# A change to a kernel

A Trainium2 kernel in raw Bass. Each change is traced through the code before it is run; then its result is given, and at the end why.

## The inputs

From the reference program:

~~~python
kernel_name = 'mk_xattn_seq_d1_seqx_r2_fdf5a8'
~~~

The reference program's inputs, by name, type and shape:

~~~text
x: float32 [2, 2048, 512]
ctx_1024: float32 [2, 77, 512]
mask_BxSxS2_bk0: bool [2, 2048, 77]
L0_xattn_qn_w: float32 [512]
L0_xattn_qn_b: float32 [512]
L0_xattn_cn_w: float32 [512]
L0_xattn_cn_b: float32 [512]
L0_xattn_n2_w: float32 [512]
L0_xattn_n2_b: float32 [512]
L0_xattn_q_w: float32 [512, 512]
L0_xattn_kv_w: float32 [512, 1024]
L0_xattn_proj_w: float32 [512, 512]
L0_xattn_proj_b: float32 [512]
L0_xattn_fc1_w: float32 [512, 2048]
L0_xattn_fc1_b: float32 [2048]
L0_xattn_fc2_w: float32 [2048, 512]
L0_xattn_fc2_b: float32 [512]
~~~

## The kernel

This version passes the check below. Parts that the changes do not touch are left out, as marked.

~~~python
import concourse.bass as bass
from concourse import mybir
F32 = mybir.dt.float32
F32R = mybir.dt.float32r
U8 = mybir.dt.uint8
ALU = mybir.AluOpType
ACT = mybir.ActivationFunctionType
AX = mybir.AxisListType
P = 128
EPS = 1e-5
FLT_MAX = 3.4028234663852886e38
HI, LO = 0, 1
# ... lines 13 to 16 left out
    def plus(self, d):
        return Unit(self.q + (self.u + d) // 2, (self.u + d) % 2)
    def slot(self):
        return (self.q % 2) * 2 + self.u
class Count:
    def __init__(self, nc, name, per, start=0):
        self.sem, self.per, self.start = nc.alloc_semaphore(name), per, start
    def after(self, unit, i):
        return unit.q * (2 * self.per) + (unit.u * self.per + self.start + i + 1)
    def wait(self, eng, unit, i):
        value = self.after(unit, i)
        if isinstance(value, int) and value <= self.start:
            return
        eng.wait_ge(self.sem, value)
def build_block(nc, x, ctx, mask, qn_w, qn_b, cn_w, cn_b, n2_w, n2_b, q_w, kv_w, proj_w, proj_b,
                fc1_w, fc1_b, fc2_w, fc2_b, out):
    B, N, C = x.shape
    M = ctx.shape[1]
    HID = fc1_w.shape[1]
    H = 16
    D = C // H
    SCALE = D ** -0.5
    KT = C // P
    HG = P // D
    GM = HG * M
    UT = 2
    UN = UT * P
    NU = B * N // UN
    NC = -(-GM // P)
    CH0 = [c * (GM - P) // (NC - 1) for c in range(NC)]
    CH0[-1] = GM - P
    SB = 512
    ST = SB // P
    NS = B * N // SB
    JT = HID // P
# ... lines 52 to 58 left out
    fc1_v = fc1_w.rearrange("(k p) (j n) -> j p k n", p=P, n=P)
    fc2_v = fc2_w.rearrange("(j p) n -> j p n", p=P)
    base = 16512
    top = [base]
    def at(name, shape, dt, offset=None):
        size = 1 if dt is U8 else 4
        for s in shape[1:]:
            size *= s
        if offset is None:
            offset = top[0]
            top[0] += (size + 31) // 32 * 32
# ... lines 70 to 76 stand in the diff
    region1 = top[0]
    wq = [at(f"wq{s}", [P, KT, C], F32R) for s in "hl"]
    kbd = [at(f"kbd{s}", [P, B, KT, GM], F32R) for s in "hl"]
# ... lines 80 to 82 left out
    wp = [at(f"wp{s}", [P, KT, C], F32R) for s in "hl"]
    vbd = [at(f"vbd{s}", [P, B, KT * NC, P], F32R) for s in "hl"]
    S = at("S", [P, 2, UT, H * M], F32)
    PT = [at(f"PT{s}", [P, 2, NC, UN], F32R) for s in "hl"]
# ... lines 87 to 96 left out
    kvw = at("kvw", [P, KT, 2 * C], F32)
    qraw = at("qraw", [P, KT, C], F32)
    praw = at("praw", [P, KT, C], F32)
    cx = at("cx", [P, B, C], F32)
    cxT = at("cxT", [P, KT, B, M], F32)
# ... lines 102 to 111 left out
    w1raw = at("w1raw", [P, 2, KT, P], F32)
    w2raw = at("w2raw", [P, 2, C], F32)
    hhat = at("hhat", [P, C], F32)
    fc2b = at("fc2b", [P, C], F32)
# ... lines 116 to 120 left out
    hve = at("hve", [P, 1], F32)
    hrs = at("hrs", [P, 1], F32)
# ... lines 123 to 129 left out
    w1 = at("w1", [P, JT, 2, KT, P], F32R)
# ... lines 131 to 134 left out
    assert top[0] <= region2 and max(end0, end2) <= 229344, (top[0], region2, end0, end2)
    x2 = [x2_0, x2_1]
    hT = [hT_0, hT_1]
# ... lines 138 to 144 stand in the diff
                                                      ("rows", "ctx", "kw", "vw", "qw", "pw", "projb"))
    d_vbd = [sem("d_vbd0"), sem("d_vbd1")]
    d_x = [sem("d_x0"), sem("d_x1")]
    d_mask = [sem("d_mask0"), sem("d_mask1")]
    d_x2st = sem("d_x2st")
    p_ident, p_half, p_zero, p_crs = (sem(f"p_{n}") for n in ("ident", "half", "zero", "crs"))
    t_cols, v_cols, v_cve, v_ctx, t_ctxT, v_ctxT = (sem(n) for n in
                                                    ("t_cols", "v_cols", "v_cve", "v_ctx", "t_ctxT", "v_ctxT"))
    t_keys, a_keys, v_keys, t_vals, a_vals, v_vals = (sem(n) for n in
                                                      ("t_keys", "a_keys", "v_keys", "t_vals", "a_vals", "v_vals"))
    t_qbias, v_qbias, v_wscale, a_wq, v_wq, a_wp, v_wp = (sem(n) for n in ("t_qbias", "v_qbias", "v_wscale", "a_wq",
                                                                           "v_wq", "a_wp", "v_wp"))
    def count(name, per, start=0):
        return Count(nc, name, per, start)
    t_scores = count("t_scores", UT * KT)
    v_scores = count("v_scores", UT * KT, 2)
# ... lines 161 to 177 left out
    v_q = count("v_q", UT, 2)
    v_bn, v_mv, v_veps = count("v_bn", UT), count("v_mv", UT), count("v_veps", 1)
    p_rstd = count("p_rstd", 1)
    v_xhat = count("v_xhat", UT)
    p_projb = count("p_projb", UT)
    p_neg = count("p_neg", 1)
    counts1 = [v_scores, t_probT, v_probT, t_av, t_proj, v_res, t_q, v_q]
    d_w1 = [sem("d_w1_0"), sem("d_w1_1")]
# ... lines 186 to 195 stand in the diff
    v_glo = count("v_glo", JT)
    t_fc2 = count("t_fc2", JT * ST)
    v_out = count("v_out", ST)
    p_fc2b = count("p_fc2b", ST)
    def f32(ap):
        return ap.bitcast(F32)
    def units(lo, hi, eng, body):
        with eng.Fori(lo // 2, hi // 2) as q:
            for u in range(2):
                body(Unit(q, u))
# ... lines 206 to 218 stand in the diff
        step(static(0), first=True)
        with eng.Fori(0, (NS - 2) // 2) as i:
            step(Unit(i, 1))
            step(Unit(i + 1, 0))
        step(static(NS - 1), last=True)
    last_unit = static(NU - 1)
    s_chain = sem("v_chain")
# ... lines 226 to 233 stand in the diff
        def load_x(n):
            sp.dma_start(xr[:, bass.ds(n.slot(), 1), :, :],
                         x_v[n.u][:, bass.ds(n.q, 1), :, :]).then_inc(d_x[n.u], 16)
# ... lines 237 to 253 stand in the diff
            own = 0 if c == 0 else CH0[c - 1] + P
            r0, r1 = max(h * M, own), min((h + 1) * M, CH0[c] + P)
            if r0 < r1:
                sp.dma_start(
                    f32(vbd[part][r0 - CH0[c]:r1 - CH0[c], b, :, :]).rearrange("p (g c) n -> p g c n", c=NC)[
# ... lines 259 to 264 stand in the diff
        def step(k, more=True):
            v_res.wait(sp, k, UT - 1)
            sp.dma_start(x2_units[k.u][:, bass.ds(k.q, 1), :, :],
                         xr[:, bass.ds(k.slot(), 1), :, :]).then_inc(d_x2st, 16)
            if more:
                sp.wait_ge(d_x2st, k.q * 32 + (k.u * 16 + 16))
# ... lines 271 to 286 stand in the diff
        def store_out(s):
            v_out.wait(sp, s, ST - 1)
# ... lines 289 to 310 stand in the diff
            for s in (Unit(i, 1), Unit(i + 1, 0)):
                store_out(s)
                load_x2(s.plus(2))
# ... lines 314 to 316 left out
        for t in range(ST):
            v_out.wait(sp, static(NS - 1), t)
            sp.dma_start(out_blocks[:, NS - 1, t, :], x2[(NS - 1) % 2][:, t, :]).then_inc(d_out, 16)
        sp.wait_ge(d_out, 16 * (NS - 1 + ST))
    def gpsimd_program(pool):
# ... lines 322 to 325 left out
                           pattern=[[-1, P]], channel_multiplier=1).then_inc(p_ident, 1)
        pool.wait_ge(p_half, 1)
        def power(dst, src, n):
# ... lines 329 to 341 stand in the diff
            if front:
                may_negate(k.plus(2))
            if back:
                add_projb(0)
            if front:
                negative(k.plus(2))
            if back:
                add_projb(1)
            if scores:
                n = k.plus(1)
                v_max.wait(pool, n, 1)
                v = S[:, n.u, 1, :].rearrange("p (h m) -> p h m", h=H)
                pool.tensor_tensor(v, v, nmax[:, n.u, 1, :].unsqueeze(2).to_broadcast([P, H, M]),
                                   ALU.add).then_inc(p_less.sem, 1)
            if norm:
                n = k.plus(3)
# ... lines 358 to 367 stand in the diff
                    v_rsum.wait(pool, n, i)
# ... lines 369 to 403 stand in the diff
            for h2 in range(2):
                for h in range(HG):
                    r = slice(h * D, (h + 1) * D)
                    i = act.activation(kbd[HI][r, :, 2 * h2:2 * h2 + 2, h * M:(h + 1) * M].rearrange("p b g m -> p g b m"),
                                       bank[4 + h2][r, 0:4 * M].rearrange("p (g b m) -> p g b m", g=2, b=B), ACT.Copy)
            i.then_inc(a_keys, 1)
        def values_hi():
            act.wait_ge(t_vals, 1)
# ... lines 412 to 420 stand in the diff
                t_q.wait(act, f.plus(-1), UT - 1)
                act.activation(xT[HI][:, :, t * P:(t + 1) * P], bA[t][:, :].rearrange("p (k n) -> p k n", k=KT),
                               ACT.Copy).then_inc(a_xT.sem, 1)
            def q_hi(h):
                t_q.wait(act, f, h)
                for m in (2 * h, 2 * h + 1):
                    i = act.activation(qT[HI][:, m, :], bA[h][:, (m % 2) * UN:(m % 2 + 1) * UN], ACT.Identity,
                                       bias=qbias[:, m:m + 1])
# ... lines 429 to 438 left out
            def av_hi(g_):
# ... lines 440 to 442 left out
                act.activation(aT[HI][:, g_, :], bV[g_ % 2][:, 0:UN], ACT.Copy).then_inc(a_av.sem, 1)
# ... lines 444 to 456 left out
            if front:
                x_hi(0)
# ... lines 459 to 513 stand in the diff
                t_proj.wait(act, last_unit, UT - 1)
# ... lines 515 to 543 stand in the diff
        i.then_inc(s_chain, 1)
        dve.wait_ge(s_chain, 1)
        for b in range(B):
            i = dve.bn_aggr(cmv[0:M, b, :], cbn[0:M, b, :])
        i.then_inc(s_chain, 1)
        dve.wait_ge(s_chain, 2)
        dve.tensor_scalar(cve[0:M, :], cmv[0:M, :, 1], EPS, None, ALU.add).then_inc(v_cve, 1)
        dve.wait_ge(t_cols, 1)
        dve.tensor_copy(cols[:, :], bank[7][:, 0:40]).then_inc(v_cols, 1)
        dve.wait_ge(v_cols, 1)
        dve.tensor_scalar(wscale[:, :], cols[:, QNW:QNW + KT], SCALE, None, ALU.mult).then_inc(v_wscale, 1)
        dve.wait_ge(p_crs, 1)
        for b in range(B):
# ... lines 557 to 577 stand in the diff
                for h in range(HG):
                    r = slice(h * D, (h + 1) * D)
                    i = dve.tensor_tensor(*(kbd[part][r, :, 2 * h2:2 * h2 + 2, h * M:(h + 1) * M].rearrange(
                        "p b g m -> p g b m") if part == LO else
                        bank[4 + h2][r, 0:4 * M].rearrange("p (g b m) -> p g b m", g=2, b=B) for part in (LO, HI)),
                        f32(kbd[HI][r, :, 2 * h2:2 * h2 + 2, h * M:(h + 1) * M]).rearrange("p b g m -> p g b m"),
                        ALU.subtract)
            i.then_inc(v_keys, 1)
        def values_lo():
            dve.wait_ge(a_vals, 1)
# ... lines 588 to 596 stand in the diff
                if i == 0:
                    p_neg.wait(dve, s, 0)
                    t_probT.wait(dve, s.plus(-2), KT * UT - 1)
                t_scores.wait(dve, s, i)
                dve.tensor_tensor(S[:, s.u, t, g_ * GM:(g_ + 1) * GM].rearrange("p (h m) -> p h m", h=HG),
                                  bS[i % 2][:, 0:GM].rearrange("p (h m) -> p h m", h=HG),
                                  negm[:, s.u, t, :].unsqueeze(1).to_broadcast([P, HG, M]),
                                  ALU.add).then_inc(v_scores.sem, 1)
            def maximum(t):
                v_scores.wait(dve, s, (t + 1) * KT - 1)
                dve.tensor_reduce(nmax[:, s.u, t, :], S[:, s.u, t, :].rearrange("p (h m) -> p h m", h=H), AX.X,
                                  ALU.max, negate=True).then_inc(v_max.sem, 1)
            def x_lo(t):
                a_xT.wait(dve, f, t)
                v = slice(t * P, (t + 1) * P)
                dve.tensor_tensor(xT[LO][:, :, v], bA[t][:, :].rearrange("p (k n) -> p k n", k=KT),
                                  f32(xT[HI][:, :, v]), ALU.subtract).then_inc(v_xT.sem, 1)
# ... lines 614 to 632 left out
            def exp_sum():
                a_exp.wait(dve, s, 0)
                dve.tensor_reduce(esum[:, s.u, 1, :], S[:, s.u, 1, :].rearrange("p (h m) -> p h m", h=H), AX.X,
                                  ALU.add).then_inc(v_esum.sem, 1)
# ... lines 637 to 642 left out
            def stats():
                dve.wait_ge(d_x[n.u], n.q * 16 + 16)
                for t in range(UT):
                    dve.bn_stats(bnst[:, t, :], xr[:, bass.ds(n.slot(), 1), t, :]).then_inc(v_bn.sem, 1)
            def variance():
# ... lines 648 to 650 left out
                dve.tensor_scalar(veps[:, :], mv[:, :, 1], EPS, None, ALU.add).then_inc(v_veps.sem, 1)
            def normed():
                p_rstd.wait(dve, n, 0)
                for t in range(UT):
                    t_xT.wait(dve, n.plus(-1), t)
                    dve.tensor_scalar(xhat[:, t:t + 1, :], xr[:, bass.ds(n.slot(), 1), t, :], mv[:, t, 0:1],
                                      rstd[:, t:t + 1], ALU.subtract, ALU.mult).then_inc(v_xhat.sem, 1)
            def residual(t):
                t_proj.wait(dve, b, t)
# ... lines 660 to 719 stand in the diff
                q_lo(1)
# ... lines 721 to 749 stand in the diff
                              ALU.subtract).then_inc(v_w2, 1)
        def h_stats(n, t):
            if t == 0:
                dve.wait_ge(d_x2[n.u], n.q * 16 + 16)
            dve.bn_stats(hbn[:, :], x2[n.u][:, t, :]).then_inc(v_hbn.sem, 1)
        def h_variance(n, t):
            dve.bn_aggr(hmv[:, :], hbn[:, :]).then_inc(v_hmv.sem, 1)
            v_hmv.wait(dve, n, t)
            dve.tensor_scalar(hve[:, :], hmv[:, 1:2], EPS, None, ALU.add).then_inc(v_hve.sem, 1)
        def h_normed(n, t):
            p_hrs.wait(dve, n, t)
            t_hT.wait(dve, n, t - 1)
            dve.tensor_scalar(hhat[:, :], x2[n.u][:, t, :], hmv[:, 0:1], hrs[:, 0:1], ALU.subtract,
                              ALU.mult).then_inc(v_hhat.sem, 1)
        def h_norm(n, t):
            h_stats(n, t)
            v_hbn.wait(dve, n, t)
            h_variance(n, t)
            h_normed(n, t)
# ... lines 769 to 776 stand in the diff
                t_fc2.wait(dve, n, (JT - 1) * ST + t)
# ... lines 778 to 786 stand in the diff
                dve.tensor_copy(gT[HI][:, j % 4, :], g[:, :]).then_inc(v_ghi.sem, 1)
                norming = not last and j in NORMS
                if norming:
                    h_stats(s.plus(1), NORMS.index(j))
                    v_hbn.wait(dve, s.plus(1), NORMS.index(j))
# ... lines 792 to 800 stand in the diff
                if not last and j - 2 in NORMS:
                    h_lo(s.plus(1), NORMS.index(j - 2))
                if norming:
                    h_variance(s.plus(1), NORMS.index(j))
# ... lines 805 to 809 left out
    def tensor_program(pe):
        pe.wait_ge(d_rows, 16 * 7)
        pe.wait_ge(p_ident, 2)
        pe.transpose(bank[7][:, 0:40], rows[:, :], ident[0:40, 0:40]).then_inc(t_cols, 1)
        pe.wait_ge(v_ctx, 1)
        for b in range(B):
            for k in range(KT):
                i = pe.transpose(bank[2 + b][:, k * M:(k + 1) * M], cx[0:M, b, k * P:(k + 1) * P], ident[0:M, 0:M])
        i.then_inc(t_ctxT, 1)
        def q_bias():
            pe.wait_ge(v_cols, 1)
# ... lines 821 to 831 stand in the diff
                    i = pe.matmul(bank[4 + g_ // 2][:, (g_ % 2) * B * M:(g_ % 2 + 1) * B * M],
# ... lines 833 to 848 stand in the diff
                if i == 0:
                    v_q.wait(pe, s, UT - 1)
                v_scores.wait(pe, s, i - 2)
                for n, (w, d) in enumerate(PRODUCTS):
                    mm = pe.matmul(bS[i % 2][:, 0:GM], qT[d][:, g_, t * P:(t + 1) * P], kbd[w][:, s.u, g_, :],
                                   start=(n == 0), stop=(n == 2))
                mm.then_inc(t_scores.sem, 1)
# ... lines 856 to 861 stand in the diff
            def q(m):
                if m == 0:
                    v_xT.wait(pe, f, UT - 1)
                n = 0
                for c in range(KT):
                    for w, d in PRODUCTS:
                        mm = pe.matmul(bA[m // 2][:, (m % 2) * UN:(m % 2 + 1) * UN], wq[w][:, c, m * P:(m + 1) * P],
                                       xT[d][:, c, :], start=(n == 0), stop=(n == 3 * KT - 1))
                        n += 1
                if m % 2:
                    mm.then_inc(t_q.sem, 1)
            def prob_T(g_):
                for t in range(UT):
# ... lines 875 to 878 left out
                    for c in range(NC):
                        r = g_ * GM + CH0[c]
                        mm = pe.transpose(bT[i % 2][:, c * P:(c + 1) * P], S[:, b.u, t, r:r + P], ident[:, :])
                    mm.then_inc(t_probT.sem, 1)
            def av(g_):
# ... lines 884 to 889 left out
                for c in range(NC):
                    for w, d in PRODUCTS:
                        mm = pe.matmul(bV[g_ % 2][:, 0:UN], vbd[w][:, b.u, g_ * NC + c, :], PT[d][:, g_ % 2, c, :],
                                       start=(n == 0), stop=(n == 3 * NC - 1))
                        n += 1
                mm.then_inc(t_av.sem, 1)
            def proj(t):
                n = 0
                for c in range(KT):
                    if t == 0 and c in (0, KT - 1):
                        v_av.wait(pe, b, KT - 2 + (c > 0))
                    for w, d in PRODUCTS:
                        mm = pe.matmul(bV[t][:, :], aT[d][:, c, t * P:(t + 1) * P], wp[w][:, c, :],
# ... lines 903 to 912 stand in the diff
                for g_ in range(KT):
# ... lines 914 to 922 stand in the diff
                score(1, 0)
# ... lines 924 to 991 stand in the diff
                n = 0
                for c in range(KT):
                    for w, d in PRODUCTS:
                        mm = pe.matmul(bF[j % 2][:, :], w1[:, j, w, c, :], hT[s.u][d][:, c, :],
                                       start=(n == 0), stop=(n == 3 * KT - 1))
                        n += 1
                mm.then_inc(t_fc1.sem, 1)
            def fc2(n, j):
                if first:
                    pe.wait_ge(v_w2, j + 1)
                v_glo.wait(pe, n, j)
                for t in range(ST):
                    if j == 0:
                        v_out.wait(pe, n.plus(-1), t)
                    for i, (w, d) in enumerate(PRODUCTS):
                        mm = pe.matmul(bC[t][:, :], gT[d][:, j % 4, t * P:(t + 1) * P], w2[:, j, w, :],
                                       start=(j == 0 and i == 0), stop=(j == JT - 1 and i == 2))
                    mm.then_inc(t_fc2.sem, 1)
            if first:
# ... lines 1011 to 1018 stand in the diff
                    fc2(s.plus(-1), JT - 2 + j)
                if not last and j - 1 in NORMS:
                    h_T(s.plus(1), NORMS.index(j - 1))
            if first:
                pe.wait_ge(v_w2, JT)
# ... lines 1024 to 1049 left out
~~~

## The check

Each version is built for the chip and then run in the instruction-level simulator with its race detector on. The run must end, and the outputs must be finite and agree with the reference within bounds. A version can fail by a data race, a semaphore race, a deadlock, NaN or inf, wrong values, a read of memory that it has not written, or a refusal by the build. The simulator fills memory that was never written with NaN and refuses most reads of bytes that still belong to an earlier tile.

## Change 1, to the kernel above

~~~diff
--- before.py
+++ after.py
@@ -70,7 +70,6 @@
         return nc.alloc_sbuf_tensor_at(name, shape, dt, offset=offset)
     ident = at("ident", [P, P], F32)
     cols = at("cols", [P, 40], F32)
-    fc1_bias = at("fc1_bias", [P, JT], F32)
     qbias = at("qbias", [P, KT], F32)
     mhalf = at("mhalf", [P, 4], F32)
     wscale = at("wscale", [P, KT], F32)
@@ -138,7 +137,7 @@
     QNW, QNB, CNW, CNB, N2W, N2B, F1B = (4 * i for i in range(7))
     bank = [nc.alloc_psum_tensor(f"bank{i}", [P, 512], F32) for i in range(8)]
     bA, bS, bT, bV = bank[0:2], bank[2:4], bank[4:6], bank[6:8]
-    bC, bF, bX, bB = [bank[i] for i in (0, 1, 6, 7)], bank[2:4], bank[4], bank[5]
+    bC, bF, bX = [bank[i] for i in (0, 1, 6, 7)], bank[2:4], bank[4]
     def sem(name):
         return nc.alloc_semaphore(name)
     d_rows, d_ctx, d_kw, d_vw, d_qw, d_pw, d_projb = (sem(f"d_{n}") for n in
@@ -186,10 +185,10 @@
     d_w2 = [sem("d_w2_0"), sem("d_w2_1")]
     d_fc2b, d_out = sem("d_fc2b"), sem("d_out")
     d_x2 = [sem("d_x2_0"), sem("d_x2_1")]
-    t_bias, v_bias, a_w1, v_w1, a_w2, v_w2 = (sem(n) for n in ("t_bias", "v_bias", "a_w1", "v_w1", "a_w2", "v_w2"))
+    a_w1, v_w1, a_w2, v_w2 = (sem(n) for n in ("a_w1", "v_w1", "a_w2", "v_w2"))
     v_hbn, v_hmv, v_hve = count("v_hbn", ST), count("v_hmv", ST), count("v_hve", ST)
     p_hrs, v_hhat = count("p_hrs", ST), count("v_hhat", ST)
-    t_hT, a_hT, v_hT = count("t_hT", ST), count("a_hT", ST), count("v_hT", ST)
+    t_hT, a_hy, a_hT, v_hT = count("t_hT", ST), count("a_hy", ST), count("a_hT", ST), count("v_hT", ST)
     t_fc1 = count("t_fc1", JT)
     a_gelu = count("a_gelu", JT)
     v_ghi = count("v_ghi", JT)
@@ -206,13 +205,16 @@
     def static(n):
         return Unit(n // 2, n % 2)
     LOOP = (0, (NU - 4) // 2 * 2)
+    NORM2 = {NU - 4: (None, 0), NU - 3: (None, 1), NU - 2: (2, 3)}
+    W1_AHEAD = 4
     def pipeline(eng, step):
         step(static(-3), norm=True)
-        step(static(-2), front=True, norm=True, keys_too=True)
-        step(static(-1), scores=True, front=True, norm=True, values_too=True)
+        step(static(-2), front=True, norm=True, prep="q")
+        step(static(-1), scores=True, front=True, norm=True, prep="scores")
         units(*LOOP, eng, lambda k: step(k, back=True, scores=True, front=True, norm=True))
         for n in range(LOOP[1], NU):
-            step(static(n), back=True, scores=n + 1 < NU, front=n + 2 < NU, norm=n + 3 < NU, tail=n == NU - 1)
+            step(static(n), back=True, scores=n + 1 < NU, front=n + 2 < NU, norm=n + 3 < NU,
+                 norm2=NORM2.get(n, (None, None)), split=n == NU - 1)
     NORMS = [5 + 2 * t for t in range(ST)]
     assert NORMS[-1] + 2 < JT
     def blocks(eng, step):
@@ -226,8 +228,6 @@
     v_zero = sem("v_zero")
     p_less = count("p_less", 1)
     v_esum = count("v_esum", 1)
-    def bias_bank(j):
-        return bF[j] if j < 2 else bB
     def h_bank(n, t):
         return bank[t % 2] if isinstance(n.q, int) and n.q == 0 and n.u == 0 else bX
     def sync_program(sp):
@@ -237,17 +237,16 @@
         def load_mask(n):
             sp.dma_start(mask_in[:, n.u:n.u + 1, :, :],
                          mask_v[n.u][:, bass.ds(n.q, 1), :, :]).then_inc(d_mask[n.u], 16)
-        load_x(static(0))
         for i, v in enumerate((qn_w, qn_b, cn_w, cn_b, n2_w, n2_b)):
             sp.dma_start(rows[4 * i:4 * i + 4, :], v.rearrange("(k p) -> k p", p=P)).then_inc(d_rows, 16)
         sp.dma_start(rows[24:40, :], fc1_b.rearrange("(k p) -> k p", p=P)).then_inc(d_rows, 16)
-        load_x(static(1))
+        load_x(static(0))
         load_mask(static(0))
         load_mask(static(1))
         sp.dma_start(projb[:, :], proj_b.rearrange("(a c) -> a c", a=1).to_broadcast([P, C])).then_inc(d_projb, 16)
-        for n in (2, 3):
-            sp.wait_ge(d_x[n % 2], 16)
-            load_x(static(n))
+        sp.wait_ge(d_x[0], 16)
+        load_x(static(1))
+        load_x(static(2))
         sp.wait_ge(v_vals, 1)
         sp.wait_ge(p_zero, 2)
         for part, b, h, c in ((part, b, h, c) for b in range(B) for part in (HI, LO) for h in range(HG) for c in range(NC)):
@@ -259,6 +258,8 @@
                         :, :, c, h * D:(h + 1) * D],
                     f32(vtok[part][r0 - h * M:r1 - h * M, b, :]).rearrange("p (g n) -> p g n", g=KT)[
                         :, :, h * D:(h + 1) * D]).then_inc(d_vbd[b], 16)
+        sp.wait_ge(d_x[1], 16)
+        load_x(static(3))
         for n in (2, 3):
             p_neg.wait(sp, static(n - 2), 0)
             load_mask(static(n))
@@ -271,16 +272,14 @@
                 load_x(k.plus(4))
                 load_mask(k.plus(4))
         units(0, NU - 4, sp, step)
-        def load_w(j, which):
-            b = j % 2
-            if which == 1:
-                if j >= 2:
-                    sp.wait_ge(v_w1, j - 1)
-                sp.dma_start(w1raw[:, b, :, :], fc1_v[j]).then_inc(d_w1[b], 16)
-            else:
-                if j >= 2:
-                    sp.wait_ge(v_w2, j - 1)
-                sp.dma_start(w2raw[:, b, :], fc2_v[j]).then_inc(d_w2[b], 16)
+        def load_w1(j):
+            if j >= 2:
+                sp.wait_ge(v_w1, j - 1)
+            sp.dma_start(w1raw[:, j % 2, :, :], fc1_v[j]).then_inc(d_w1[j % 2], 16)
+        def load_w2(j):
+            if j >= 2:
+                sp.wait_ge(v_w2, j - 1)
+            sp.dma_start(w2raw[:, j % 2, :], fc2_v[j]).then_inc(d_w2[j % 2], 16)
         def load_x2(s):
             sp.dma_start(x2[s.u][:, :, :].unsqueeze(1),
                          x2_blocks[:, bass.ds(s.q * 2 + s.u, 1), :, :]).then_inc(d_x2[s.u], 16)
@@ -289,22 +288,23 @@
             sp.dma_start(out_blocks[:, bass.ds(s.q * 2 + s.u, 1), :, :],
                          x2[s.u][:, :, :].unsqueeze(1)).then_inc(d_out, 16)
             sp.wait_ge(d_out, s.q * 32 + (s.u * 16 + 16))
-        step(static(NU - 4), more=False)
         load_x2(static(0))
         sp.dma_start(fc2b[:, :], fc2_b.rearrange("(a c) -> a c", a=1).to_broadcast([P, C])).then_inc(d_fc2b, 16)
         for j in range(2):
-            load_w(j, 1)
-            load_w(j, 2)
-        for n in range(NU - 3, NU):
+            load_w1(j)
+            load_w2(j)
+        for n in range(NU - 4, NU - 1):
             step(static(n), more=False)
+        for j in range(2, W1_AHEAD + 2):
+            load_w1(j)
+        step(static(NU - 1), more=False)
         t_proj.wait(sp, last_unit, UT - 1)
         sp.wait_ge(d_x2st, 16 * NU)
-        load_w(2, 1)
-        load_w(2, 2)
         load_x2(static(1))
-        for j in range(3, JT):
-            load_w(j, 1)
-            load_w(j, 2)
+        for j in range(2, JT):
+            load_w2(j)
+            if j + W1_AHEAD < JT:
+                load_w1(j + W1_AHEAD)
         store_out(static(0))
         load_x2(static(2))
         with sp.Fori(0, (NS - 2) // 2 - 1) as i:
@@ -329,13 +329,16 @@
             return pool.tensor_tensor(dst, src, mhalf[0:n, 0:src.shape[1]], ALU.pow)
         pool.wait_ge(v_cve, 1)
         power(crs[0:M, :], cve[0:M, :], M).then_inc(p_crs, 1)
+        for t in vbd:
+            pool.memset(f32(t[:, :, :, :]).rearrange("p a b c -> p (a b c)"), 0.0).then_inc(p_zero, 1)
         def may_negate(n):
             pool.wait_ge(d_mask[n.u], n.q * 16 + 16)
             v_scores.wait(pool, n.plus(-2), UT * KT - 1)
         def negative(n):
             pool.tensor_scalar(negm[:, n.u, :, :], mask_in[:, n.u, :, :], -FLT_MAX, 1.0, ALU.mult,
                                ALU.mult).then_inc(p_neg.sem, 1)
-        def step(k, back=False, scores=False, front=False, norm=False, keys_too=False, values_too=False, tail=False):
+        def step(k, back=False, scores=False, front=False, norm=False, prep=None,
+                 norm2=(None, None), split=False):
             def add_projb(t):
                 v = xr[:, bass.ds(k.slot(), 1), t, :]
                 pool.tensor_tensor(v, v, projb[:, :].unsqueeze(1), ALU.add).then_inc(p_projb.sem, 1)
@@ -358,10 +361,8 @@
                 v_veps.wait(pool, n, 0)
                 v_xhat.wait(pool, n.plus(-1), UT - 1)
                 power(rstd[:, :], veps[:, :], P).then_inc(p_rstd.sem, 1)
-                if isinstance(k.q, int) and k.q == -2:
-                    for t in vbd:
-                        pool.memset(f32(t[:, :, :, :]).rearrange("p a b c -> p (a b c)"), 0.0).then_inc(p_zero, 1)
-                    pool.wait_ge(d_projb, 16)
+            if norm2[0] is not None:
+                h_norm(static(0), norm2[0])
             if scores:
                 n = k.plus(1)
                 for i, t in enumerate((1, 0)):
@@ -369,35 +370,30 @@
                     v = S[:, n.u, t, :].rearrange("p (h m) -> p h m", h=H)
                     pool.tensor_tensor(v, v, rsum[:, n.u, t, :].unsqueeze(2).to_broadcast([P, H, M]),
                                        ALU.mult).then_inc(p_prob.sem, 1)
+            if prep == "scores":
+                pool.wait_ge(d_projb, 16)
+            if norm2[1] is not None:
+                h_norm(static(0), norm2[1])
+        def h_norm(n, t):
+            v_hve.wait(pool, n, t)
+            power(hrs[:, :], hve[:, :], P).then_inc(p_hrs.sem, 1)
+            if isinstance(n.q, int) and n.q == 0 and n.u == 0 and t == 0:
+                pool.wait_ge(d_fc2b, 16)
+            v_hhat.wait(pool, n, t)
+            v = x2[n.u][:, t, :]
+            pool.tensor_tensor(v, v, fc2b[:, :], ALU.add).then_inc(p_fc2b.sem, 1)
         pipeline(pool, step)
         def step2(s, first=False, last=False):
-            def norm(n, t):
-                v_hve.wait(pool, n, t)
-                power(hrs[:, :], hve[:, :], P).then_inc(p_hrs.sem, 1)
-            def bias(n, t):
-                v_hhat.wait(pool, n, t)
-                v = x2[n.u][:, t, :]
-                pool.tensor_tensor(v, v, fc2b[:, :], ALU.add).then_inc(p_fc2b.sem, 1)
-            if first:
-                pool.wait_ge(d_fc2b, 16)
-                for t in range(ST):
-                    norm(s, t)
-                    bias(s, t)
             for j in range(JT):
                 if not last and j in NORMS:
-                    norm(s.plus(1), NORMS.index(j))
-                    bias(s.plus(1), NORMS.index(j))
+                    h_norm(s.plus(1), NORMS.index(j))
         blocks(pool, step2)
     def scalar_program(act):
         act.dma_start(cx[0:M, :, :], ctx.rearrange("b m c -> m b c")).then_inc(d_ctx, 16)
+        act.dma_start(kvw[:, :, C:2 * C], kv_w[:, C:2 * C].rearrange("(k p) n -> p k n", p=P)).then_inc(d_vw, 16)
+        act.dma_start(kvw[:, :, 0:C], kv_w[:, 0:C].rearrange("(k p) n -> p k n", p=P)).then_inc(d_kw, 16)
         act.dma_start(qraw[:, :, :], q_w.rearrange("(k p) n -> p k n", p=P)).then_inc(d_qw, 16)
-        act.dma_start(kvw[:, :, 0:C], kv_w[:, 0:C].rearrange("(k p) n -> p k n", p=P)).then_inc(d_kw, 16)
-        act.dma_start(kvw[:, :, C:2 * C], kv_w[:, C:2 * C].rearrange("(k p) n -> p k n", p=P)).then_inc(d_vw, 16)
         act.dma_start(praw[:, :, :], proj_w.rearrange("(k p) n -> p k n", p=P)).then_inc(d_pw, 16)
-        act.wait_ge(v_wscale, 1)
-        act.wait_ge(d_qw, 16)
-        for k in range(KT):
-            act.activation(wq[HI][:, k, :], qraw[:, k, :], ACT.Copy, scale=wscale[:, k:k + 1]).then_inc(a_wq, 1)
         def keys_hi():
             act.wait_ge(t_keys, 1)
             act.wait_ge(v_zero, 2)
@@ -412,9 +408,14 @@
             for b in range(B):
                 i = act.activation(vtok[HI][0:M, b, :], bank[6 + b][0:M, :], ACT.Copy)
             i.then_inc(a_vals, 1)
-            act.wait_ge(d_pw, 16)
-            act.activation(wp[HI][:, :, :], praw[:, :, :], ACT.Copy).then_inc(a_wp, 1)
-        def step(k, back=False, scores=False, front=False, norm=False, keys_too=False, values_too=False, tail=False):
+        values_hi()
+        act.wait_ge(v_wscale, 1)
+        act.wait_ge(d_qw, 16)
+        for k in range(KT):
+            act.activation(wq[HI][:, k, :], qraw[:, k, :], ACT.Copy, scale=wscale[:, k:k + 1]).then_inc(a_wq, 1)
+        keys_hi()
+        def step(k, back=False, scores=False, front=False, norm=False, prep=None,
+                 norm2=(None, None), split=False):
             b, s, f = k, k.plus(1), k.plus(2)
             def x_hi(t):
                 t_xT.wait(act, f, t)
@@ -459,55 +460,56 @@
                 x_hi(1)
             if back:
                 prob_hi(0)
-            if tail:
+            if split:
                 w1_hi(0)
             if back:
                 prob_hi(1)
-            if tail:
-                h_hi(static(0), 0)
+            if split:
+                w1_hi(1)
+            if norm2[0] is not None:
+                h_hi(static(0), norm2[0])
             if scores:
                 exps(0, 0, 4)
+            if prep == "q":
+                act.wait_ge(v_qbias, 1)
             if front:
                 q_hi(0)
             if back:
                 av_hi(0)
                 prob_hi(2)
-            if tail:
-                h_hi(static(0), 1)
             if scores:
                 exps(0, 4, 8)
             if back:
                 av_hi(1)
                 prob_hi(3)
-            if tail:
-                h_hi(static(0), 2)
+            if split:
+                w1_hi(2)
             if scores:
                 exps(0, 8, 11)
             if back:
                 av_hi(2)
-            if tail:
-                h_hi(static(0), 3)
             if scores:
                 exp_all(1)
             if front:
                 q_hi(1)
             if back:
                 av_hi(3)
-            if values_too:
-                values_hi()
+            if prep == "scores":
+                act.wait_ge(d_pw, 16)
+                act.activation(wp[HI][:, :, :], praw[:, :, :], ACT.Copy).then_inc(a_wp, 1)
             if scores:
                 exps(0, 11, 16)
-            if keys_too:
-                keys_hi()
+            if norm2[1] is not None:
+                h_hi(static(0), norm2[1])
+            if split:
+                w1_hi(3)
         def w1_hi(j):
             act.wait_ge(d_w1[j % 2], 16 * (j // 2) + 16)
             if j == 0:
                 t_scores.wait(act, last_unit, UT * KT - 1)
-            if j == JT - 3:
+            if j == W1_AHEAD:
                 t_proj.wait(act, last_unit, UT - 1)
-            for k in range(KT):
-                i = act.activation(w1[:, j, HI, k, :], w1raw[:, j % 2, k, :], ACT.Copy, scale=cols[:, N2W + k:N2W + k + 1])
-            i.then_inc(a_w1, 1)
+            act.activation(w1[:, j, HI, :, :], w1raw[:, j % 2, :, :], ACT.Copy).then_inc(a_w1, 1)
         def w2_hi(j):
             act.wait_ge(d_w2[j % 2], 16 * (j // 2) + 16)
             if j == 0:
@@ -515,29 +517,35 @@
             act.activation(w2[:, j, HI, :], w2raw[:, j % 2, :], ACT.Copy).then_inc(a_w2, 1)
         def h_hi(n, t):
             t_hT.wait(act, n, t)
+            for k in range(KT):
+                v = h_bank(n, t)[:, k * P:(k + 1) * P]
+                i = act.activation(v, v, ACT.Identity,
+                                   bias=cols[:, N2B + k:N2B + k + 1], scale=cols[:, N2W + k:N2W + k + 1])
+            i.then_inc(a_hy.sem, 1)
+            a_hy.wait(act, n, t)
             act.activation(hT[n.u][HI][:, :, t * P:(t + 1) * P],
                            h_bank(n, t)[:, :].rearrange("p (k n) -> p k n", k=KT), ACT.Copy).then_inc(a_hT.sem, 1)
         pipeline(act, step)
         def step2(s, first=False, last=False):
             if first:
-                w1_hi(1)
                 w2_hi(0)
-                w2_hi(1)
             for j in range(JT):
                 t_fc1.wait(act, s, j)
                 v_glo.wait(act, s, j - 1)
-                act.activation(g[:, :], bF[j % 2][:, :], ACT.Gelu, bias=fc1_bias[:, j:j + 1]).then_inc(a_gelu.sem, 1)
-                if first and j + 2 < JT:
-                    w1_hi(j + 2)
-                    w2_hi(j + 2)
+                act.activation(g[:, :], bF[j % 2][:, :], ACT.Gelu, bias=cols[:, F1B + j:F1B + j + 1]).then_inc(a_gelu.sem, 1)
+                if first and j + W1_AHEAD < JT:
+                    w1_hi(j + W1_AHEAD)
+                if first and j + 1 < JT:
+                    w2_hi(j + 1)
                 if not last and j - 1 in NORMS:
                     h_hi(s.plus(1), NORMS.index(j - 1))
         blocks(act, step2)
     def vector_program(dve):
         for c in counts1:
             dve.sem_inc(c.sem, c.start)
-        for t in kbd:
-            dve.memset(f32(t[:, :, :, :]).rearrange("p a b c -> p (a b c)"), 0.0).then_inc(v_zero, 1)
+        def zero_keys(part):
+            dve.memset(f32(kbd[part][:, :, :, :]).rearrange("p a b c -> p (a b c)"), 0.0).then_inc(v_zero, 1)
+        zero_keys(HI)
         dve.wait_ge(d_ctx, 16)
         for b in range(B):
             i = dve.bn_stats(cbn[0:M, b, :], cx[0:M, b, :])
@@ -557,21 +565,23 @@
             i = dve.tensor_scalar(cx[0:M, b, :], cx[0:M, b, :], cmv[0:M, b, 0:1], crs[0:M, b:b + 1],
                                   ALU.subtract, ALU.mult)
         i.then_inc(v_ctx, 1)
+        dve.wait_ge(t_ctxT, 1)
+        for b in range(B):
+            for k in range(KT):
+                i = dve.tensor_scalar(cxT[:, k, b, :], bank[2 + b][:, k * M:(k + 1) * M],
+                                      cols[:, CNW + k:CNW + k + 1], cols[:, CNB + k:CNB + k + 1], ALU.mult, ALU.add)
+        i.then_inc(v_ctxT, 1)
+        zero_keys(LO)
         def q_weights():
-            dve.wait_ge(t_ctxT, 1)
-            for b in range(B):
-                for k in range(KT):
-                    i = dve.tensor_scalar(cxT[:, k, b, :], bank[2 + b][:, k * M:(k + 1) * M],
-                                          cols[:, CNW + k:CNW + k + 1], cols[:, CNB + k:CNB + k + 1], ALU.mult, ALU.add)
-            i.then_inc(v_ctxT, 1)
             dve.wait_ge(v_wscale, 1)
             for k in range(KT):
                 dve.wait_ge(a_wq, k + 1)
                 i = dve.scalar_tensor_tensor(out=wq[LO][:, k, :], in0=qraw[:, k, :], scalar=wscale[:, k:k + 1],
                                              in1=f32(wq[HI][:, k, :]), op0=ALU.mult, op1=ALU.subtract)
             i.then_inc(v_wq, 1)
+        def q_bias():
             dve.wait_ge(t_qbias, 1)
-            dve.tensor_scalar(qbias[:, :], bank[6][:, 0:KT], SCALE, None, ALU.mult).then_inc(v_qbias, 1)
+            dve.tensor_scalar(qbias[:, :], bank[2][:, 0:KT], SCALE, None, ALU.mult).then_inc(v_qbias, 1)
         def keys_lo():
             dve.wait_ge(a_keys, 1)
             for h2 in range(2):
@@ -588,9 +598,11 @@
             for b in range(B):
                 i = dve.tensor_tensor(vtok[LO][0:M, b, :], bank[6 + b][0:M, :], f32(vtok[HI][0:M, b, :]), ALU.subtract)
             i.then_inc(v_vals, 1)
+        def proj_weights():
             dve.wait_ge(a_wp, 1)
             dve.tensor_tensor(wp[LO][:, :, :], praw[:, :, :], f32(wp[HI][:, :, :]), ALU.subtract).then_inc(v_wp, 1)
-        def step(k, back=False, scores=False, front=False, norm=False, keys_too=False, values_too=False, tail=False):
+        def step(k, back=False, scores=False, front=False, norm=False, prep=None,
+                 norm2=(None, None), split=False):
             b, s, f, n = k, k.plus(1), k.plus(2), k.plus(3)
             def masked(t, g_):
                 i = t * KT + g_
@@ -660,60 +672,63 @@
                 p_projb.wait(dve, b, t)
                 v = xr[:, bass.ds(b.slot(), 1), t, :]
                 dve.tensor_tensor(v, bV[t][:, :].unsqueeze(1), v, ALU.add).then_inc(v_res.sem, 1)
-            if keys_too:
+            if prep == "q":
+                values_lo()
                 q_weights()
-            if front:
-                x_lo(0)
+                keys_lo()
             if scores:
                 masked(0, 0)
                 masked(0, 1)
             if front:
+                x_lo(0)
                 x_lo(1)
+            if prep == "q":
+                q_bias()
             if scores:
                 masked(0, 2)
                 masked(0, 3)
             if back:
                 prob_lo(0)
-            if tail:
-                h_norm(static(0), 0)
+            if split:
                 w1_lo(0)
+            if norm2[0] is not None:
+                h_norm(static(0), norm2[0])
             if scores:
                 masked(1, 0)
                 masked(1, 1)
                 maximum(0)
             if back:
                 prob_lo(1)
-            if tail:
-                h_lo(static(0), 0)
-                h_norm(static(0), 1)
+            if split:
+                w1_lo(1)
+            if norm2[0] is not None:
+                h_lo(static(0), norm2[0])
             if scores:
                 masked(1, 2)
                 masked(1, 3)
                 maximum(1)
+            if norm2[1] is not None:
+                h_stats(static(0), norm2[1])
             if back:
                 av_lo(0)
                 prob_lo(2)
-            if tail:
-                h_lo(static(0), 1)
-                h_norm(static(0), 2)
+            if norm2[1] is not None:
+                v_hbn.wait(dve, static(0), norm2[1])
+                h_variance(static(0), norm2[1])
             if front:
                 q_lo(0)
             if back:
                 av_lo(1)
                 prob_lo(3)
-            if tail:
-                h_lo(static(0), 2)
-                h_norm(static(0), 3)
+            if split:
+                w1_lo(2)
+            if norm2[1] is not None:
+                h_normed(static(0), norm2[1])
             if norm:
                 stats()
+                v_bn.wait(dve, n, UT - 1)
             if back:
                 av_lo(2)
-            if tail:
-                h_lo(static(0), 3)
-            if norm:
-                v_bn.wait(dve, n, UT - 1)
-            if scores:
-                exp_sum()
             if norm:
                 variance()
             if front:
@@ -721,29 +736,26 @@
             if back:
                 av_lo(3)
             if scores:
+                exp_sum()
                 recip(1)
-            if values_too:
-                values_lo()
+            if prep == "scores":
+                proj_weights()
             if norm:
                 normed()
             if back:
                 residual(0)
             if scores:
                 recip(0)
+            if norm2[1] is not None:
+                h_lo(static(0), norm2[1])
+            if split:
+                w1_lo(3)
             if back:
                 residual(1)
-            if keys_too:
-                keys_lo()
         def w1_lo(j):
-            dve.wait_ge(t_bias, j + 1)
-            dve.tensor_tensor(fc1_bias[:, j:j + 1], bias_bank(j)[:, j:j + 1], cols[:, F1B + j:F1B + j + 1],
-                              ALU.add).then_inc(v_bias, 1)
             dve.wait_ge(a_w1, j + 1)
-            for k in range(KT):
-                i = dve.scalar_tensor_tensor(out=w1[:, j, LO, k, :], in0=w1raw[:, j % 2, k, :],
-                                             scalar=cols[:, N2W + k:N2W + k + 1], in1=f32(w1[:, j, HI, k, :]),
-                                             op0=ALU.mult, op1=ALU.subtract)
-            i.then_inc(v_w1, 1)
+            dve.tensor_tensor(w1[:, j, LO, :, :], w1raw[:, j % 2, :, :], f32(w1[:, j, HI, :, :]),
+                              ALU.subtract).then_inc(v_w1, 1)
         def w2_lo(j):
             dve.wait_ge(a_w2, j + 1)
             dve.tensor_tensor(w2[:, j, LO, :], w2raw[:, j % 2, :], f32(w2[:, j, HI, :]),
@@ -769,8 +781,7 @@
         def h_lo(n, t):
             a_hT.wait(dve, n, t)
             v = slice(t * P, (t + 1) * P)
-            dve.tensor_tensor(hT[n.u][LO][:, :, v], h_bank(n, t)[:, :].rearrange("p (k n) -> p k n", k=KT),
-                              f32(hT[n.u][HI][:, :, v]), ALU.subtract).then_inc(v_hT.sem, 1)
+            dve.tensor_tensor(hT[n.u][LO][:, :, v], h_bank(n, t)[:, :].rearrange("p (k n) -> p k n", k=KT), f32(hT[n.u][HI][:, :, v]), ALU.subtract).then_inc(v_hT.sem, 1)
         pipeline(dve, step)
         def step2(s, first=False, last=False):
             def output(n, t):
@@ -778,9 +789,7 @@
                 p_fc2b.wait(dve, n, t)
                 dve.tensor_tensor(x2[n.u][:, t, :], bC[t][:, :], x2[n.u][:, t, :], ALU.add).then_inc(v_out.sem, 1)
             if first:
-                w1_lo(1)
                 w2_lo(0)
-                w2_lo(1)
             for j in range(JT):
                 a_gelu.wait(dve, s, j)
                 t_fc2.wait(dve, s, (j - 3) * ST - 1)
@@ -792,9 +801,10 @@
                 v_ghi.wait(dve, s, j)
                 dve.tensor_tensor(gT[LO][:, j % 4, :], g[:, :], f32(gT[HI][:, j % 4, :]),
                                   ALU.subtract).then_inc(v_glo.sem, 1)
-                if first and j + 2 < JT:
-                    w1_lo(j + 2)
-                    w2_lo(j + 2)
+                if first and j + W1_AHEAD < JT:
+                    w1_lo(j + W1_AHEAD)
+                if first and j + 1 < JT:
+                    w2_lo(j + 1)
                 if not first and j == 1:
                     for t in range(ST):
                         output(s.plus(-1), t)
@@ -821,11 +831,10 @@
             pe.wait_ge(d_qw, 16)
             for m in range(KT):
                 for k in range(KT):
-                    i = pe.matmul(bank[6][:, m:m + 1], qraw[:, k, m * P:(m + 1) * P], cols[:, QNB + k:QNB + k + 1],
+                    i = pe.matmul(bank[2][:, m:m + 1], qraw[:, k, m * P:(m + 1) * P], cols[:, QNB + k:QNB + k + 1],
                                   start=(k == 0), stop=(k == KT - 1))
             i.then_inc(t_qbias, 1)
         def keys():
-            pe.wait_ge(v_ctxT, 1)
             pe.wait_ge(d_kw, 16)
             for g_ in range(KT):
                 for k in range(KT):
@@ -833,16 +842,17 @@
                                   kvw[:, k, g_ * P:(g_ + 1) * P], cxT[:, k, :, :].rearrange("p b m -> p (b m)"),
                                   start=(k == 0), stop=(k == KT - 1))
             i.then_inc(t_keys, 1)
-            pe.wait_ge(v_keys, 1)
         def values():
+            pe.wait_ge(v_cols, 1)
+            pe.wait_ge(v_ctxT, 1)
             pe.wait_ge(d_vw, 16)
-            pe.wait_ge(v_qbias, 1)
             for b in range(B):
                 for k in range(KT):
                     i = pe.matmul(bank[6 + b][0:M, :], cxT[:, k, b, :], kvw[:, k, C:2 * C],
                                   start=(k == 0), stop=(k == KT - 1))
             i.then_inc(t_vals, 1)
-        def step(k, back=False, scores=False, front=False, norm=False, keys_too=False, values_too=False, tail=False):
+        def step(k, back=False, scores=False, front=False, norm=False, prep=None,
+                 norm2=(None, None), split=False):
             b, s, f = k, k.plus(1), k.plus(2)
             def score(t, g_):
                 i = t * KT + g_
@@ -856,6 +866,8 @@
             def x_T(t):
                 v_xhat.wait(pe, f, t)
                 v_q.wait(pe, f.plus(-1), t)
+                if t == 0 and norm2 == NORM2[NU - 3]:
+                    v_hT.wait(pe, static(0), 0)
                 for c in range(KT):
                     mm = pe.transpose(bA[t][:, c * P:(c + 1) * P], xhat[:, t, c * P:(c + 1) * P], ident[:, :])
                 mm.then_inc(t_xT.sem, 1)
@@ -903,10 +915,12 @@
                                        start=(n == 0), stop=(n == 3 * KT - 1))
                         n += 1
                 mm.then_inc(t_proj.sem, 1)
+            if prep == "scores":
+                pe.wait_ge(v_keys, 1)
             if front:
                 x_T(0)
                 x_T(1)
-            if keys_too:
+            if prep == "q":
                 q_bias()
                 pe.wait_ge(v_wq, 1)
             if scores:
@@ -914,9 +928,8 @@
                     score(0, g_)
             if back:
                 prob_T(0)
-            if tail:
-                bias(0)
-                bias(1)
+            if norm2[0] is not None:
+                h_T(static(0), norm2[0])
             if front:
                 q(0)
             if scores:
@@ -924,68 +937,51 @@
                 score(1, 1)
             if back:
                 prob_T(1)
-            if tail:
-                h_T(static(0), 0)
             if front:
                 q(1)
             if scores:
                 score(1, 2)
                 score(1, 3)
-            if values_too:
-                values()
             if back:
                 av(0)
                 prob_T(2)
-            if tail:
-                h_T(static(0), 1)
             if front:
                 q(2)
             if back:
                 av(1)
                 prob_T(3)
-            if tail:
-                h_T(static(0), 2)
-            if back:
                 av(2)
-            if tail:
-                h_T(static(0), 3)
             if front:
                 q(3)
             if back:
                 av(3)
+            if norm2[1] is not None:
+                h_T(static(0), norm2[1])
+            if back:
                 proj(0)
                 proj(1)
-            if keys_too:
-                keys()
-            if values_too:
+            if prep == "scores":
                 pe.wait_ge(v_vals, 1)
                 pe.wait_ge(v_wp, 1)
                 for b in range(B):
                     pe.wait_ge(d_vbd[b], 16 * 12)
-        def bias(j):
-            pe.wait_ge(d_w1[j % 2], 16 * (j // 2) + 16)
-            if j == 0:
-                v_scores.wait(pe, last_unit, UT * KT - 1)
-            if j >= 2:
-                pe.wait_ge(v_bias, j)
-            for k in range(KT):
-                mm = pe.matmul(bias_bank(j)[:, j:j + 1], w1raw[:, j % 2, k, :], cols[:, N2B + k:N2B + k + 1],
-                               start=(k == 0), stop=(k == KT - 1))
-            mm.then_inc(t_bias, 1)
         def h_T(n, t):
             v_hhat.wait(pe, n, t)
-            v_hT.wait(pe, n, t - (1 if h_bank(n, t) is bX else 2))
+            if h_bank(n, t) is bX:
+                v_hT.wait(pe, n, t - 1)
+            else:
+                v_hT.wait(pe, n, t - 2)
+                v_q.wait(pe, last_unit.plus(-1) if t == 0 else last_unit, t % 2)
             for c in range(KT):
                 mm = pe.transpose(h_bank(n, t)[:, c * P:(c + 1) * P], hhat[:, c * P:(c + 1) * P], ident[:, :])
             mm.then_inc(t_hT.sem, 1)
-        pe.wait_ge(v_cols, 1)
+        values()
+        keys()
         pipeline(pe, step)
         def step2(s, first=False, last=False):
             def fc1(j):
                 if first:
                     pe.wait_ge(v_w1, j + 1)
-                    if j == 0:
-                        pe.wait_ge(v_bias, 2)
                 if j == 0:
                     v_hT.wait(pe, s, ST - 1)
                 a_gelu.wait(pe, s, j - 2)
@@ -1011,8 +1007,6 @@
                 v_res.wait(pe, last_unit, UT - 1)
             for j in range(JT):
                 fc1(j)
-                if first and j + 2 < JT:
-                    bias(j + 2)
                 if j >= 2:
                     fc2(s, j - 2)
                 elif not first:
~~~

### Trace

1. Hunks in diff order.
 - `fc1_bias`, `bB`, `t_bias`, `v_bias` and `bias_bank` go; `a_hy` is new.
 - `pipeline` gets `prep`, `norm2` and `split`, with `NORM2 = {NU - 4: (None, 0), NU - 3: (None, 1), NU - 2: (2, 3)}` and `W1_AHEAD = 4`.
 - SP: x loads are reordered; `load_w` is split into `load_w1` and `load_w2`; `load_x2(static(0))`, `fc2b` and the first weights load before step NU-4.
 - Pool: the `vbd` memset moves before the pipeline; `h_norm` is called in the pipeline, once after the `norm` part and once at the step's end.
 - ACT: DMA order changes; `values_hi` and `keys_hi` move ahead of the pipeline, with wq now between them; `h_hi` applies norm weight and bias in PSUM; `w1_hi` is a plain copy.
 - DVE: `zero_keys` is split; cxT moves early; `q_bias` reads bank 2; `h_stats`, `h_variance`, `h_normed` and `h_lo` are spread over a step.
 - PE: `values()` and `keys()` run before the pipeline; `h_T` and `x_T` gain waits; `bias` goes.

2. Removed names. `fc1_bias` was read by the Gelu, which now reads `cols[:, F1B + j:F1B + j + 1]`. The waits on `v_bias` and `t_bias` in `fc1`, `w1_lo` and `bias` disappear with their increments. Applying `cols[N2W]` and `cols[N2B]` in `h_hi` replaces the weight scaling and the bias matmul: (w·h + b) times fc1 is the same sum. The ACT in-place write is fp32 in PSUM, which is legal, and `a_hy.wait` orders the following read.

3. x loads. Is each increment distinguishable? `load_x(0)` brings d_x[0] to 16, and `sp.wait_ge(d_x[0], 16)` precedes `load_x(2)`, which brings it to 32. `load_x(1)` brings d_x[1] to 16, and the wait comes before `load_x(3)`. No two loads share a semaphore in flight. Unit 1 loads before `v_vals` is waited, so DVE stats in step -2 do not depend on the later waits.

4. Startup on PE. `values()` writes banks 6 and 7; bank 7 held the rows transpose, read before `v_cols`, which is waited. `keys()` writes banks 4 and 5. Step -2 writes banks 0 and 1, then `q_bias` writes bank 2, whose ctxT data was read before `v_ctxT`, waited in `values()`. Is the DVE read of bank 2 finished before `score` in step -1 writes it? ACT waits `v_qbias` before `q_hi(0)`, and PE's score waits `v_q` of that unit, so the chain is ordered.

5. Startup cycle check. ACT's `values_hi` needs t_vals, wq needs v_wscale and d_qw, and `keys_hi` needs t_keys and v_zero 2. DVE issues both memsets before the pipeline and reaches `values_lo` after step -3, whose norm needs only x 0 and `p_rstd`. Pool gives `p_rstd` after `v_cve`, the memsets and `v_veps`. DVE then runs `values_lo`, `q_weights`, `keys_lo`, the x_lo calls and `q_bias`; PE does x_T, then `q_bias`, then waits `v_wq`. No cycle here. SP's vbd transfers wait v_vals and p_zero 2, both reachable.

6. PSUM bank 0 with the early norm. In step NU-4 `h_T(static(0), 0)` waits `v_q` of unit NU-2, index 0, the last user of bA[0]. In step NU-3 `x_T(0)` waits `v_hT` of tile 0, since `norm2 == NORM2[NU - 3]`. Tile 1 on bank 1 waits `v_q` of the last unit, index 1. Tiles 2 and 3 wait v_hT 0 and 1 as well. These are closed by the printed waits.

7. Does the early `h_norm` on Pool agree in order with DVE? Take step k = NU-4. Its flags are back, scores (NU-3 < NU), front (NU-2 < NU) and norm (NU-1 < NU), with norm2 = (None, 0).
 DVE order in this step:
 - `h_stats(static(0), 0)`, av_lo(0), prob_lo(2)
 - `h_variance(static(0), 0)`, giving v_hve = 1
 - q_lo(0), av_lo(1), prob_lo(3)
 - `h_normed(static(0), 0)`, which starts with `p_hrs.wait(dve, n, t)`, value 1
 - only then `stats()`, `variance()`, `exp_sum()`, `recip(1)`, `normed()`, `recip(0)`.

8. Pool order in the same step: negation and add_projb parts, then under `if norm:` with n = NU-1, `v_veps.wait(pool, n, 0)`. `v_veps` has per 1 and start 0, so the value is q·2 + u + 1 = NU. After it come the rstd power, the probability scaling with its `v_rsum` waits, and last `if norm2[1] is not None: h_norm(static(0), norm2[1])`, whose power increments `p_hrs`.

9. Who brings `v_veps` to NU? Only DVE's `variance()`, once per step with norm, at `dve.tensor_scalar(veps[:, :], mv[:, :, 1], EPS, ...).then_inc(v_veps.sem, 1)`. Steps -3 to NU-5 supply n = 0 to NU-2, that is NU-1 increments. The NU-th is in step NU-4, after `h_normed` in DVE's stream. DVE blocks on p_hrs ≥ 1 while Pool blocks on v_veps ≥ NU. Nothing else increments `p_hrs`: the other call on Pool is `norm2[0]`, which is None here. Each waits for the other.

10. Could another path break it? Both streams run in order: a blocked wait holds everything behind it on that engine. Step NU-4 is unrolled for any NU, since LOOP ends at or below NU-4 and norm2 is fetched for static n. The `v_rsum` wait would close a second cycle, because the recip calls also stand after `h_normed`; the body of recip is left out, but the `v_veps` cycle needs no unseen line.

11. Remaining places. With the (2, 3) pair at NU-2, norm is False, but Pool's tile 3 `h_norm` still follows the `v_rsum` waits while DVE's `h_normed` precedes recip. For w1, `w1_hi(0)` waits the last scores and `w1_hi(4)` the last proj; `load_w1(j)` waits v_w1 at j-1, and for j up to 5 SP has already passed steps up to NU-2, while the w1_lo calls 0 to 3 sit in step NU-1 before residual(1). Loading j = 5 needs v_w1 ≥ 4, given by `w1_lo(3)`, with no need of SP's last store, so that closes. Placement of x2_0 and hT_0 is in left-out lines and cannot be judged.

12. Weighing. Values and startup ordering hold on the printed lines. The certain fault is the DVE/Pool cycle in step NU-4: `p_hrs.wait` in `h_normed` ahead of `variance()`, against `v_veps.wait` ahead of `h_norm`. It occurs on every schedule, and no earlier race was found. The forecast is that the run stops with both engines waiting.

Verdict before the run: it deadlocks (chance of passing: 3 in 100).

### Result

The version deadlocked.

~~~text
DeadlockException: Deadlock detected!
simulate(): machine quiescent with 13 timeline(s) still parked — deadlock:
  Core 0: DVE waits for PL, PL waits for DVE.
  The program has branches, so an instruction said to be still to come may never run.
  Core 0: DVE is stuck at I-2179 (TensorScalarPtr, kernel.py:774): p_hrs (Sem179) is 0 and must be >= 1. PL I-552 (TensorTensor, kernel.py:329) would add 1, but comes 4 instructions after I-545, where PL is stuck; 15 more instructions would add to it.
  Core 0: PL is stuck at I-545 (EventSemaphore, just before kernel.py:329): v_veps (Sem159) is 15 and must be >= 16. DVE I-2189 (TensorScalarPtr, kernel.py:663) would add 1, but comes 7 instructions after I-2179, where DVE is
~~~

## Trying a fix

Step 9 found it: `p_hrs` 0 against 1 on DVE, `v_veps` 15 against 16 on Pool. The same slip recurs in step NU-2: Pool waits `v_max` before tile 2's `h_norm`, DVE `h_normed` before `maximum(1)`. Pool must follow DVE's order for both `norm2` entries.

~~~diff
--- before.py
+++ after.py
@@ -351,4 +351,6 @@
             if back:
                 add_projb(1)
+            if norm2[0] is not None:
+                h_norm(static(0), norm2[0])
             if scores:
                 n = k.plus(1)
@@ -357,4 +359,6 @@
                 pool.tensor_tensor(v, v, nmax[:, n.u, 1, :].unsqueeze(2).to_broadcast([P, H, M]),
                                    ALU.add).then_inc(p_less.sem, 1)
+            if norm2[1] is not None:
+                h_norm(static(0), norm2[1])
             if norm:
                 n = k.plus(3)
@@ -362,6 +366,4 @@
                 v_xhat.wait(pool, n.plus(-1), UT - 1)
                 power(rstd[:, :], veps[:, :], P).then_inc(p_rstd.sem, 1)
-            if norm2[0] is not None:
-                h_norm(static(0), norm2[0])
             if scores:
                 n = k.plus(1)
@@ -373,6 +375,4 @@
             if prep == "scores":
                 pool.wait_ge(d_projb, 16)
-            if norm2[1] is not None:
-                h_norm(static(0), norm2[1])
         def h_norm(n, t):
             v_hve.wait(pool, n, t)
~~~

Pool now serves tile 2 before its `v_max` wait, and tiles 0, 1 and 3 after `p_less` but before `v_veps` and `v_rsum`, as DVE orders them. ACT, PE and SP waits in steps NU-4 to NU-1 then close on the printed lines, and no count or space total changes. The remaining risk is a fault that the deadlock hid, most likely an overlap of the early `x2_0` or `hT_0`, whose placement is left out. Passing is more likely than not. Chance of passing: 74 in 100.

The patched version passed the check.

The pass confirms that the patch cures both ordering faults: it keeps every wait and all of the change. The `norm2[0]` move was not run alone, so the fault in step NU-2 rests on reading the code, and nothing ran on a chip. Pool's `p_rstd` and `p_prob` work now stands behind `h_norm`. "Pool must follow DVE's order" is too strong: moving DVE's calls could also break the cycles. The forecast's `v_rsum` order rests partly on left-out `recip`.

## Why change 1 failed

The code decides it: each engine's stream is held at its blocked wait, so two waits deadlock when the increments that could meet each one all lie behind the other. Before the change, Pool served block 0's norms in `step2`, and DVE asked for them in step NU-1, where Pool had no `v_max`, `v_veps` or `v_rsum` wait left.

A chip would hang too: the Trainium skill's page "Debugging Trainium Hangs" lists an unsatisfiable set of semaphore waits as a cause of hangs.

The trace in hindsight. The verdict before the run was right, and for the true cause. Steps 7 to 9 decided it. Step 9 is too broad where it says that nothing else increments `p_hrs` and names `norm2[0]` as the other call: Pool's `step2` also calls `h_norm`. Those calls come after Pool's blocked wait, so the cycle stands.

Step 8 passes over the `scores` part between `add_projb` and `if norm:`, with its `v_max.wait(pool, n, 1)`. For that reason the trace missed the NU-2 cycle through `h_norm(static(0), 2)` and `maximum(1)`. The `v_rsum` cycles of steps 10 and 11 rest partly on the left-out body of `recip`. They were not reached, and the patched version puts both `h_norm` calls ahead of the `v_rsum` waits.

Its pass also settles the startup, bank and placement questions of steps 3 to 6 and 11 for the simulator, since the patch leaves those lines alone.

To carry over. When a helper that waits and signals in both directions is placed into two engines' step programs, write both orders side by side for every step. Check that there is no pair of waits, one on each engine, such that every increment still needed by each comes only after the other. A round trip whose request is issued before the wait for its answer is sound only where no wait ahead of the answer needs an increment that comes only after the wait for that answer, and a cycle may also run through further engines.
